# A change to a kernel

A Trainium2 kernel in raw Bass. Each change is traced through the code before it is run; then its result is given, and at the end why.

## The inputs

The reference program's inputs, by name, type and shape:

~~~text
L0_attn_x: float32 [2, 1024, 128]
L0_attn_ln_w: float32 [128]
L0_attn_ln_b: float32 [128]
L0_attn_qkv_w: float32 [384, 128]
L0_attn_qkv_b: float32 [384]
L0_attn_out_w: float32 [128, 128]
L0_attn_out_b: float32 [128]
L0_ffn_gate_w: float32 [128, 64]
L0_ffn_gate_b: float32 [64]
L0_ffn_w1: float32 [64, 128, 512]
L0_ffn_b1: float32 [64, 512]
L0_ffn_w2: float32 [64, 512, 128]
L0_ffn_b2: float32 [64, 128]
L1_attn_W_rvk: float32 [384, 128]
L1_attn_W_out: float32 [128, 128]
L1_attn_time_decay: float32 [128]
L1_attn_time_first: float32 [128]
L1_ffn_Wg: float32 [128, 8]
L1_ffn_W1: float32 [8, 128, 256]
L1_ffn_b1: float32 [8, 256]
L1_ffn_W2: float32 [8, 256, 128]
L1_ffn_b2: float32 [8, 128]
~~~

## The kernel

This version passes the check below. Parts that the changes do not touch are left out, as marked.

~~~python
from contextlib import ExitStack
import concourse.bass as bass
from concourse import mybir
ALU = mybir.AluOpType
ACT = mybir.ActivationFunctionType
AX = mybir.AxisListType.X
F32 = mybir.dt.float32
F16 = mybir.dt.float16
BF16 = mybir.dt.bfloat16
U32 = mybir.dt.uint32
I32 = mybir.dt.int32
P = 128
D = 128
# ... lines 14 to 16 left out
def build(nc, x_d, ln_w_d, ln_b_d, qkv_w_d, qkv_b_d, out_w_d, out_b_d, gate_w_d, gate_b_d, w1_d, b1_d, w2_d, b2_d,
          rvk_w_d, rout_w_d, decay_d, first_d, wg_d, mw1_d, mb1_d, mw2_d, mb2_d, out_d):
    B, N, _ = x_d.shape
    T = B * N
    NT = T // P
    CH = 4
    NC = NT // CH
    BLK = CH * P
    HEADS, HD = 16, 8
    HG = 4
    NHG = HEADS // HG
    NG = NC * NHG
    KT_TILES = N // P
    VW = 16
# ... lines 31 to 39 left out
    EARLY = N // BLK
    PBUF = 4
# ... lines 42 to 64 left out
    with ExitStack() as ctx:
        def sb(name, shape, dt=F32):
            return ctx.enter_context(nc.sbuf_tensor(name, shape, dt))
        def sem(name):
            return ctx.enter_context(nc.semaphore(name))
        RA = sb("region_a", [P, 11776])
        RB = sb("region_b", [P, 20480])
# ... lines 72 to 74 left out
        X = carve(RA, 0, 2048).rearrange("p (t d) -> p t d", d=D)
        QKA = carve(RA, 2048, 4096).rearrange("p (s t d) -> p s t d", s=2, d=D)
        KS = carve(RA, 6144, 1024, F16).rearrange("p (n w d) -> p n w d", w=4, d=HD)
        QS = carve(RA, 7168, 1024, F16).rearrange("p (n w d) -> p n w d", w=4, d=HD)
# ... lines 79 to 81 left out
        RANK = carve(RA, 0, 1536, F16).rearrange("p (k t r) -> p k t r", k=TOPK, r=CAP)
        WHO = carve(RA, 6144, 1536, F16).rearrange("p (k t e) -> p k t e", k=TOPK, e=E0)
        RW = 2816
        ring_w1 = [carve(RA, RW * i, 1024).rearrange("p (e n) -> p e n", e=2) for i in range(RING)]
        ring_w2 = [carve(RA, RW * i + 1024, 1024).rearrange("p (e c d) -> p e c d", e=2, d=D) for i in range(RING)]
# ... lines 87 to 91 left out
        MW2 = carve(RA, 2048, 2048).rearrange("p (e c d) -> p e c d", e=E1, d=D)
        KT = carve(RB, 0, 4096, F16).rearrange("p (g n) -> p g n", g=NHG)
        QT = carve(RB, 4096, 4096, F16).rearrange("p (g n) -> p g n", g=NHG)
        VA = carve(RB, 8192, 4096).rearrange("p (t h w) -> p t h w", h=HEADS, w=VW)
        PR = carve(RB, 12288, 8192).rearrange("p (a j n) -> p a j n", a=PBUF, j=HG)
        HN = carve(RB, 12288, 2048).rearrange("p (t d) -> p t d", d=D)
        XNT = carve(RB, 14336, 1024).rearrange("p (a n) -> p a n", a=2)
        HT = carve(RB, 15360, 1024).rearrange("p (a n) -> p a n", a=2)
        TMPs = [TMP, carve(RB, 16384, 1024)]
        KSs = [KS, carve(RB, 17408, 1024, F16).rearrange("p (n w d) -> p n w d", w=4, d=HD)]
        QSs = [QS, carve(RB, 18432, 1024, F16).rearrange("p (n w d) -> p n w d", w=4, d=HD)]
# ... lines 103 to 107 left out
        BASE = sb("base", [P, NT, D])
        XN = sb("xn", [P, NT, D])
        ident = sb("ident", [P, P])
        ident16 = sb("ident16", [P, P], F16)
        before = sb("before", [P, P], BF16)
        ones = sb("ones", [P, P], BF16)
        iota_e = sb("iota_e", [P, E0])
# ... lines 115 to 122 stand in the diff
        out_b = sb("out_b", [P, D])
        WG = sb("wg", [P, E1])
        MB2 = sb("mb2", [E1, D])
        ST = sb("bn", [P, NT, 6])
# ... lines 127 to 149 left out
        OH = sb("heads_out", [P, NC, CH, NHG, 32])
        OTs = sb("av_out", [P, 2, BLK])
        STG = sb("x1_rows", [P, 2560])
        HB = sb("h_rows", [P, RING, H0])
# ... lines 154 to 156 left out
        Y = MIO[:, RING * P:2 * RING * P].rearrange("p (i d) -> p i d", d=D)
        y_even, y_odd = XN[:].rearrange("p t d -> p (t d)")[:, 0:CH * TOPK * D], sb("y_rows", [P, CH * TOPK * D])[:]
        YGS = [r.rearrange("p (t k d) -> p t k d", k=TOPK, d=D) for r in (y_even, y_odd)]
        KSL = sb("k_split", [P, 1024])
        NL = sb("norms_late", [P, NC - EARLY, 128])
        def halves(words):
            return words.bitcast(F16).rearrange("p (n w d) -> p n w d", w=4, d=HD)
# ... lines 164 to 166 left out
        XN2 = carve(STG, 0, 512).rearrange("p (t d) -> p t d", d=D)
        XN2T = carve(STG, 512, 2048).rearrange("p (c n) -> p c n", c=NC)
        GTT = XN[:].rearrange("p t d -> p (t d)")[:, CH * TOPK * D:CH * TOPK * D + BLK]
        OTT = KSL[:, 0:BLK]
# ... lines 171 to 181 left out
        PP, AA, BB = (HB[:].rearrange("p i n -> p (i n)")[:, (BLK + 1) * i:(BLK + 1) * (i + 1)] for i in range(3))
        NEGW = sb("neg_w", [P, 1])
        ps = [ctx.enter_context(nc.psum_tensor(f"bank{i}", [P, 512], F32)) if i > 3 else None for i in range(8)]
        S = ctx.enter_context(nc.psum_tensor("scores", [P, HG, 512], F32))
# ... lines 186 to 194 stand in the diff
            ot_ps ot_sb x1_ps x1_sb var2_ready std2_ready xn2_ready xn2t_ps xn2t_sb lg2_ps l8_ready p8_exp g_ready
            rvk_ps kx_sb vx_sb er_sb gt_ps gt_sb d_ready d_exp combined first_combined pool_wkv rw_ready decay_exp up2 relu_done down2 acc_done fin_ps fin_sb""".split()
        s = {n: sem(n) for n in names}
        x_in = [sem(f"x_in{c}") for c in range(NC)]
# ... lines 199 to 212 left out
        def _(sp):
            for c in range(NC):
                sp.dma_start(X[:, CH * c:CH * c + CH, :], x_v[:, CH * c:CH * c + CH, :]).then_inc(x_in[c], 16)
            sp.dma_start(WL[:, 3], out_w_d).then_inc(s["w_in"], 16)
            sp.dma_start(qkv_b[:], qkv_b_d.partition_broadcast(P)).then_inc(s["c_in"], 16)
# ... lines 218 to 221 left out
            for dst, src in ((WL1[:, 0:3], rvk_w_d.rearrange("(j p) d -> p j d", p=P)), (WL1[:, 3], rout_w_d),
                             (SMALL[0:16], mb1_d.rearrange("e (c p) -> (e c) p", p=P)),
                             (SMALL[16:17], decay_d.unsqueeze(0)), (SMALL[17:18], first_d.unsqueeze(0))):
                sp.dma_start(dst, src).then_inc(s["w1_in"], 16)
            sp.wait_ge(s["xn_ready"], NC)
# ... lines 227 to 241 left out
            sp.wait_ge(s["late_split"], 2 * (NC - EARLY))
# ... lines 243 to 271 left out
        def _(pool):
            link = chain(pool, "pool_chain")
            g = nc.gpsimd
            link(g.memset(ident[:], 0.0))
            g.affine_select(out=ident[:], in_=ident[:], compare_op=ALU.not_equal, fill=1.0, base=0,
                            pattern=[[-1, P]], channel_multiplier=1).then_inc(s["const_ready"], 1)
            link(g.memset(VA, 0.0))
            g.memset(VA[:, :, :, HD:HD + 1], 1.0).then_inc(s["const_ready"], 1)
            link(g.memset(ident16[:], 0.0))
            g.affine_select(out=ident16[:], in_=ident16[:], compare_op=ALU.not_equal, fill=1.0, base=0,
# ... lines 282 to 284 left out
            g.affine_select(out=before[:], in_=before[:], compare_op=ALU.is_gt, fill=0.0, base=0,
                            pattern=[[1, P]], channel_multiplier=-1)
            g.iota(iota_e[:], [[1, E0]], base=0, channel_multiplier=0, allow_small_or_imprecise_dtypes=True)
            g.iota(TOK[:], [[P, NT]], base=0, channel_multiplier=1, allow_small_or_imprecise_dtypes=True
                   ).then_inc(s["const_ready"], 1)
            pool.wait_ge(s["c_in"], 80)
            def late_squares(c):
                pool.wait_ge(s["qkv_sb"], CH * (c + 1))
                pool.wait_ge(s["nq_ready"], c % 2 + 1)
                qk = QKA[:, :, CH * c:CH * c + CH, :].rearrange("p s t d -> p s (t d)")
                g.tensor_tensor(TMPs[c % 2].rearrange("p (s n) -> p s n", s=2), qk, qk, ALU.mult).then_inc(s["late_in"], 1)
            for c in range(EARLY):
# ... lines 297 to 310 stand in the diff
                g.tensor_tensor(BASE[:, rows, :], X[:, rows, :], XN[:, rows, :], ALU.add).then_inc(s["base_done"], 1)
            for c in range(NC):
                rows = slice(CH * c, CH * c + CH)
                pool.wait_ge(s["base_done"], NC)
                g.tensor_tensor(BASE[:, rows, :], BASE[:, rows, :], out_b[:].unsqueeze(1).to_broadcast([P, CH, D]), ALU.add
# ... lines 316 to 318 left out
            pool.wait_ge(s["late_split"], 2 * (NC - EARLY))
# ... lines 320 to 332 left out
            def combine(c):
                pool.wait_ge(gathered[c], 16 * TOPK * CH)
                chunk = slice(CH * c, CH * c + CH)
                n = (TOPK + 1) * (c - 2)
                y = YGS[c % 2]
                g.tensor_tensor(y, y, GE[:, chunk, :].unsqueeze(3).to_broadcast([P, CH, TOPK, D]), ALU.mult
                                ).then_inc(s["combined"], 1)
                for k in range(TOPK):
                    pool.wait_ge(s["combined"], n + k + 1)
                    g.tensor_tensor(BASE[:, chunk, :], BASE[:, chunk, :], y[:, :, k, :], ALU.add).then_inc(s["combined"], 1)
            def mix(c):
# ... lines 344 to 346 left out
                g.tensor_tensor(D2, KX, PP[:, 1:BLK + 1], ALU.subtract).then_inc(s["pool_wkv"], 1)
                pool.wait_ge(s["d_ready"], 4 * c + 3)
                g.tensor_tensor(F1, PP[:, 0:BLK], PM, ALU.subtract).then_inc(s["pool_wkv"], 1)
# ... lines 350 to 365 left out
            mix(2)
            mix(3)
        @block.scalar
# ... lines 369 to 375 stand in the diff
                a.activation(SD[:, CH * c:CH * c + CH], VE[:, CH * c:CH * c + CH], ACT.Sqrt).then_inc(s["std_ready"], 1)
            def deviations2(n, tiles):
                act.wait_ge(s["hvar_ready"], n)
                a.activation(RH[:, tiles], V2[:, tiles], ACT.Sqrt, bias=EPS[:]).then_inc(s["hstd_ready"], 1)
            def normed_rows(c):
                act.wait_ge(s["hscale_ready"], min(c, 2) + 1)
                for t in range(CH * c, CH * c + CH):
                    last = a.activation(HN[:, t, :], X[:, t, :], ACT.Identity, bias=NB[:, t:t + 1], scale=RH[:, t:t + 1])
                last.then_inc(s["hn_ready"], 1)
            def gate_cols(c):
                act.wait_ge(s["xnt_ps"], c + 1)
                if c >= 2:
                    act.wait_ge(s["lg_ps"], c - 1)
                a.activation(XNT[:, c % 2], ps[c % 2][:], ACT.Copy).then_inc(s["xnt_sb"], 1)
            def qkv_cols(c):
                act.wait_ge(s["hnt_ps"], c + 1)
# ... lines 392 to 397 stand in the diff
                    act.wait_ge(s["nq_ready"], c - 1)
                a.activation(TMPs[c % 2].rearrange("p (s n) -> p s n", s=2),
                             QKA[:, :, CH * c:CH * c + CH, :].rearrange("p s t d -> p s (t d)"), ACT.Square).then_inc(s["sq_ready"], 1)
# ... lines 401 to 415 stand in the diff
            deviations(2)
            normed_rows(0)
# ... lines 418 to 450 stand in the diff
                for h in range(2):
# ... lines 452 to 457 stand in the diff
                                 ).then_inc(s["exp_done"], 1)
            def gelus(G):
                for i in range(RING):
                    act.wait_ge(s["htr_sb"], RING * G + (i + 1))
                    a.activation(HTS[:, i], HTS[:, i], ACT.Gelu).then_inc(s["gelu_done"], 1)
            def sqrt2(c):
                act.wait_ge(s["var2_ready"], c - 1)
                a.activation(SD[:, 0:CH], MV[:, 0:CH, 1], ACT.Sqrt).then_inc(s["std2_ready"], 1)
            def before_norm(c):
# ... lines 467 to 473 stand in the diff
            def keys(c):
                if c:
                    act.wait_ge(s["rw_ready"], c)
                act.wait_ge(s["rvk_ps"], 3 * c + 1)
                a.activation(KX, ps[6][:], ACT.Copy).then_inc(s["kx_sb"], 1)
# ... lines 479 to 481 left out
            def values_in(c):
                act.wait_ge(s["rvk_ps"], 3 * c + 2)
                a.activation(VX, ps[5][:], ACT.Copy).then_inc(s["vx_sb"], 1)
# ... lines 485 to 487 left out
            def gates_cols(c):
                act.wait_ge(s["gt_ps"], c + 1)
                a.activation(GTT[0:E1], ps[5][0:E1], ACT.Copy).then_inc(s["gt_sb"], 1)
# ... lines 491 to 500 left out
            def relus(c, e):
                for k in range(HC1):
# ... lines 503 to 506 left out
                    a.activation(HS[:, e % 2, k], ps[2 * (e % 2) + k][:], ACT.Relu, bias=COL[:, HC1 * e + k:HC1 * e + k + 1]
# ... lines 508 to 547 left out
        def _(dve):
            link = chain(dve, "dve_chain")
            v = nc.vector
            def variances(c):
# ... lines 552 to 558 left out
                v.tensor_scalar(VE[:, CH * c:CH * c + CH], MV[:, CH * c:CH * c + CH, 1], LN_EPS, None, ALU.add).then_inc(s["var_ready"], 1)
            def normalise(c):
                dve.wait_ge(s["std_ready"], c + 1)
# ... lines 562 to 564 left out
                last.then_inc(s["xn_ready"], 1)
            def variances2(tiles):
                link(v.tensor_tensor(V2[:, tiles], MV[:, tiles, 1], RS[:, tiles], ALU.mult))
                v.tensor_tensor(V2[:, tiles], V2[:, tiles], RS[:, tiles], ALU.mult).then_inc(s["hvar_ready"], 1)
            def scales2(n, tiles):
                dve.wait_ge(s["hstd_ready"], n)
                link(v.reciprocal(RH[:, tiles], RH[:, tiles]))
                link(v.tensor_tensor(RH[:, tiles], RH[:, tiles], RS[:, tiles], ALU.mult))
                v.scalar_tensor_tensor(NB[:, tiles], MV[:, tiles, 0], -1.0, RH[:, tiles], ALU.mult, ALU.mult).then_inc(s["hscale_ready"], 1)
# ... lines 574 to 577 left out
            variances2(slice(0, CH))
            variances(2)
            scales2(1, slice(0, CH))
            normalise(1)
            variances2(slice(CH, 2 * CH))
            variances(3)
            scales2(2, slice(CH, 2 * CH))
            normalise(2)
            normalise(3)
            variances2(slice(2 * CH, NT))
            scales2(3, slice(2 * CH, NT))
            def square_sums(c):
# ... lines 590 to 604 stand in the diff
            def split_cols(c, dst, bank, ready, done):
                dve.wait_ge(s[ready], c + 1)
                v.tensor_copy(dst[:, :, BLK * c:BLK * c + BLK], S[:, bank:bank + 2].rearrange("p b n -> p (b n)").bitcast(F16)
                              .rearrange("p (g n) -> p g n", g=NHG)).then_inc(s[done], 1)
            def keys_cols(c):
# ... lines 610 to 615 stand in the diff
                v.reciprocal(NS[:], NS[:]).then_inc(s["inv_ready"], 1)
                dve.wait_ge(s["inv_ready"], c + 1)
                ka = QKA[:, 1, CH * c:CH * c + CH, :].rearrange("p t (h d) -> p (t h) d", d=HD)
                v.tensor_tensor(ka, ka, NS[:, 64:128].unsqueeze(2).to_broadcast([P, CH * HEADS, HD]), ALU.mult).then_inc(s["kn_ready"], 1)
            def low_keys(c):
                dve.wait_ge(s["hi_k"], c + 1)
                k = KSs[c % 2]
                ka = QKA[:, 1, CH * c:CH * c + CH, :].rearrange("p t (h d) -> p (t h) d", d=HD)
                v.tensor_tensor(k[:, :, 1:4:2, :], ka.unsqueeze(2).to_broadcast([P, CH * HEADS, 2, HD]), k[:, :, 0:4:2, :],
                                ALU.subtract).then_inc(s["lo_k"], 1)
            projected(0)
            projected(1)
            square_sums(0)
            projected(2)
# ... lines 630 to 645 stand in the diff
                link(v.tensor_scalar(NL[:], NL[:], NORM_EPS, None, ALU.max))
                link(v.reciprocal(NL[:], NL[:]))
            def late_split(c, si):
                n = CH * HEADS
                parts = {1: (late_k[c - EARLY], slice(0, 4, 2), slice(1, 4, 2)), 0: (late_q[c - EARLY], slice(0, 2), slice(2, 4))}
                dst, hi, lo = parts[si]
                x = QKA[:, si, CH * c:CH * c + CH, :].rearrange("p t (h d) -> p (t h) d", d=HD)
                inv = NL[:, c - EARLY, 64 * si:64 * si + 64].unsqueeze(2).to_broadcast([P, n, HD])
                link(v.tensor_tensor(x, x, inv, ALU.mult))
                x2 = x.unsqueeze(2).to_broadcast([P, n, 2, HD])
                link(v.tensor_copy(dst[:, :, hi, :], x2))
                v.tensor_tensor(dst[:, :, lo, :], x2, dst[:, :, hi, :], ALU.subtract).then_inc(s["late_split"], 1)
            def late_cols(i, c):
                dve.wait_ge(s["late_ps"], i + 1)
                dst = (QT if i % 2 else KT)[:, :, BLK * c:BLK * c + BLK]
                for h in range(2):
                    last = v.tensor_copy(dst[:, 2 * h:2 * h + 2, :], ps[5 + h][:].bitcast(F16).rearrange("p (g n) -> p g n", g=2))
                last.then_inc(s["late_sb"], 1)
            def evacuate(g):
                dve.wait_ge(s["av_done"], KT_TILES * (g + 1))
# ... lines 666 to 668 left out
            def divide(g):
# ... lines 670 to 672 left out
                link(v.reciprocal(sums, o[:, :, :, HD]))
                for t in range(CH):
                    last = v.tensor_tensor(OH[:, g // NHG, t, g % NHG, :].rearrange("p (j d) -> p j d", d=HD), o[:, t, :, 0:HD],
                                           sums[:, t, :].unsqueeze(2).to_broadcast([P, HG, HD]), ALU.mult)
                last.then_inc(s["ep_used"], 1)
# ... lines 678 to 690 stand in the diff
            for k in range(TOPK):
                last = v.tensor_tensor(EQ[:, k], iota_e[:].unsqueeze(1).to_broadcast([P, NT, E0]),
                                       IXF[:, :, k:k + 1].to_broadcast([P, NT, E0]), ALU.is_equal)
            link(last)
            link(v.tensor_tensor(MH[:], EQ[:, 0], EQ[:, 1], ALU.add))
            link(v.tensor_tensor(MH[:], MH[:], EQ[:, 2], ALU.add))
            link(v.memset(MPRE[:, 0, :], 0.0))
            for t in range(1, NT):
                last = v.tensor_tensor(MPRE[:, t, :], MPRE[:, t - 1, :], MH[:, t - 1, :], ALU.add)
# ... lines 700 to 703 left out
            link(v.tensor_reduce(GS[:], GE[:], AX, ALU.add))
            link(v.reciprocal(GS[:], GS[:]))
            link(v.tensor_tensor(GE[:], GE[:], GS[:].unsqueeze(2).to_broadcast([P, NT, TOPK]), ALU.mult))
            def slots():
# ... lines 708 to 710 left out
                for k in range(TOPK):
                    for h in range(2):
                        rows = slice(NT // 2 * h, NT // 2 * (h + 1))
                        last = v.tensor_tensor(tmp[:, rows, :], ps[5 + h][:].rearrange("p (t e) -> p t e", e=E0), EQ[:, k, rows, :], ALU.mult)
                    link(last)
                    link(v.tensor_reduce(POS[:, k, :], tmp, AX, ALU.add))
# ... lines 717 to 719 left out
                link(v.scalar_tensor_tensor(SLF[:], ix, float(CAP), SLF[:], ALU.mult, ALU.add))
                v.tensor_copy(SLG[:], SLF[:]).then_inc(s["ranked"], 1)
            def slot_hots():
                dve.wait_ge(s["ranked"], 1)
                for k in range(TOPK):
                    v.tensor_tensor(RANK[:, k], iota_e[:, 0:CAP].unsqueeze(1).to_broadcast([P, NT, CAP]),
                                    POS[:, k, :].unsqueeze(2).to_broadcast([P, NT, CAP]), ALU.is_equal)
                    v.tensor_tensor(WHO[:, k], EQ[:, k], TOK[:].unsqueeze(2).to_broadcast([P, NT, E0]), ALU.mult)
# ... lines 728 to 746 left out
            def moe_cols(G, i):
# ... lines 748 to 751 left out
                v.tensor_tensor(HTS[:, i].rearrange("p (c e n) -> p c e n", c=HC0, n=CAP), ps[5 + i % 2][:].rearrange("p (c e n) -> p c e n", c=HC0, n=CAP),
                                b1_cols[:, :, first:first + 2].unsqueeze(3).to_broadcast([P, HC0, 2, CAP]), ALU.add).then_inc(s["htr_sb"], 1)
            def moe_y(G):
# ... lines 755 to 758 left out
                v.tensor_tensor(Y, ps[7][:].rearrange("p (i d) -> p i d", d=D), ring_b2, ALU.add).then_inc(s["y_sb"], 1)
            def combine(c):
# ... lines 761 to 763 left out
                for k in range(TOPK):
                    for t in range(CH * c, CH * c + CH):
                        last = v.scalar_tensor_tensor(BASE[:, t, :], YGS[c % 2][:, t - CH * c, k, :], GE[:, t, k:k + 1], BASE[:, t, :], ALU.mult, ALU.add)
# ... lines 767 to 770 left out
            def x1_norm(c):
                chunk = slice(CH * c, CH * c + CH)
# ... lines 773 to 776 left out
                v.tensor_tensor(xs, xs, ps[5][:].rearrange("p (t d) -> p t d", d=D), ALU.add).then_inc(s["x1_sb"], 1)
# ... lines 778 to 784 left out
                if c >= 2:
                    v.tensor_scalar(MV[:, 0:CH, 1], MV[:, 0:CH, 1], LN_EPS, None, ALU.add).then_inc(s["var2_ready"], 1)
            def inverse_root():
                link(v.tensor_scalar(VN[:], MV[:, 0:CH, 1], LN_EPS, None, ALU.add))
                link(v.tensor_scalar(YN[:].bitcast(U32), VN[:].bitcast(U32), 1, None, ALU.logical_shift_right))
                link(v.tensor_scalar(YN[:].bitcast(I32), YN[:].bitcast(I32), -1.0, 1597463007.0, ALU.mult, ALU.add))
                for i in range(3):
                    link(v.scalar_tensor_tensor(TN[:], YN[:], -0.5, YN[:], ALU.mult, ALU.mult))
                    link(v.tensor_tensor(TN[:], TN[:], VN[:], ALU.mult))
                    link(v.scalar_tensor_tensor(YN[:] if i < 2 else RS[:, 0:CH], TN[:], 1.5, YN[:], ALU.add, ALU.mult))
# ... lines 795 to 802 left out
                for t in range(CH):
                    last = v.tensor_scalar(XN2[:, t, :], BASE[:, CH * c + t, :], MV[:, t, 0:1], RS[:, t:t + 1], ALU.subtract, ALU.mult)
                last.then_inc(s["xn2_ready"], 1)
            def attention_rows(c):
# ... lines 807 to 813 stand in the diff
            def keys(c):
                dve.wait_ge(s["rvk_ps"], 3 * c + 1)
                v.tensor_copy(KX, ps[6][:]).then_inc(s["kx_sb"], 1)
# ... lines 817 to 822 left out
            def gates_in(c):
# ... lines 824 to 826 left out
                v.tensor_tensor(L8[:], lg, S4[:].unsqueeze(2).to_broadcast([P, CH, E1]), ALU.subtract).then_inc(s["l8_ready"], 1)
            def gates(c):
                dve.wait_ge(s["p8_exp"], c + 1)
                link(v.tensor_reduce(S4[:], P8[:], AX, ALU.add))
                link(v.reciprocal(S4[:], S4[:]))
                link(v.tensor_tensor(P8[:], P8[:], S4[:].unsqueeze(2).to_broadcast([P, CH, E1]), ALU.mult))
# ... lines 833 to 840 left out
                iota = iota_e[:, 0:E1].unsqueeze(1).to_broadcast([P, CH, E1])
                v.tensor_tensor(g8, iota, I8F[:, :, 0:1].to_broadcast([P, CH, E1]), ALU.is_equal)
                link(v.tensor_tensor(L8[:], iota, I8F[:, :, 1:2].to_broadcast([P, CH, E1]), ALU.is_equal))
                link(v.tensor_tensor(g8, g8, L8[:], ALU.add))
                v.tensor_tensor(g8, g8, P8[:], ALU.mult).then_inc(s["g_ready"], 1)
            def time_mix(c):
                scan = v.tensor_tensor_scan
                dve.wait_ge(s["kx_sb"], c + 1)
                for st, first in ((PP, NEG_BIG), (AA, 0.0), (BB, 0.0)):
                    if (c * BLK) % N == 0:
                        last = v.memset(st[:, 0:1], first)
                    else:
                        last = v.tensor_copy(st[:, 0:1], st[:, BLK:BLK + 1])
                link(last)
                now, new = slice(0, BLK), slice(1, BLK + 1)
                scan(PP[:, new], NEGW[:].to_broadcast([P, BLK]), KX, PP[:, 0:1], ALU.add, ALU.max).then_inc(s["d_ready"], 1)
                dve.wait_ge(s["d_ready"], 4 * c + 1)
                v.scalar_tensor_tensor(D1, PP[:, now], NEGW[:], PP[:, new], ALU.add, ALU.subtract).then_inc(s["d_ready"], 1)
            def time_mix_first(c):
                now = slice(0, BLK)
                v.scalar_tensor_tensor(PM, KX, FIRST, PP[:, now], ALU.add, ALU.max).then_inc(s["d_ready"], 1)
                dve.wait_ge(s["d_ready"], 4 * c + 3)
                v.scalar_tensor_tensor(F2, KX, FIRST, PM, ALU.add, ALU.subtract).then_inc(s["d_ready"], 1)
# ... lines 864 to 894 left out
            def mixed(c):
                dve.wait_ge(s["fin_ps"], c + 1)
                xs = BASE[:, CH * c:CH * c + CH, :]
                v.tensor_tensor(xs, xs, ps[6][:].rearrange("p (t d) -> p t d", d=D), ALU.add).then_inc(s["fin_sb"], 1)
# ... lines 899 to 1016 left out
        def _(pe):
            mm, tr = nc.tensor.matmul, nc.tensor.transpose
            def turn(src, c, bank, ready, done, freed):
                pe.wait_ge(s[ready], c + 1)
                if c >= 2:
                    pe.wait_ge(s[freed], c - 1)
                for j in range(CH):
                    last = tr(ps[bank][:, P * j:P * j + P], src[:, CH * c + j, :], ident[:])
                last.then_inc(s[done], 1)
            def turn_xn(c):
                turn(XN, c, c % 2, "xn_ready", "xnt_ps", "xnt_sb")
            def turn_hn(c):
                turn(HN, c, 2 + c % 2, "hn_ready", "hnt_ps", "ht_sb")
            def project(c):
                pe.wait_ge(s["ht_sb"], c + 1)
                for j in range(CH):
# ... lines 1033 to 1038 stand in the diff
                if c:
                    pe.wait_ge(s["lg_sb"], c)
                for j in range(CH):
                    last = mm(ps[7][:, P * j:P * j + P], XNT[:, c % 2, P * j:P * j + P], gate_w[:].rearrange("p h e -> p (h e)"), start=True, stop=True)
# ... lines 1043 to 1050 stand in the diff
            turn_hn(0)
            turn_xn(1)
            pe.wait_ge(s["wt_sb"], 2)
            pe.wait_ge(s["c_in"], 80)
            for c in range(NC):
                if 1 <= c < NC - 1:
                    turn_hn(c + 1)
                project(c)
                if c == 0:
                    turn_hn(1)
                if c + 2 < NC:
# ... lines 1062 to 1067 stand in the diff
            tr(ps[5][:, 0:18], SMALL[:], ident[0:18, 0:18]).then_inc(s["wt_ps"], 1)
            pe.wait_ge(s["const_ready"], 3)
# ... lines 1070 to 1076 stand in the diff
                        pe.wait_ge(s[freed], c)
                    cols = src.rearrange("p (t g j) w d -> p t g (j w d)", t=CH, g=NHG)
                    for g in range(NHG):
                        dst = S[:, bank + g // 2].bitcast(F16).rearrange("p (g t n) -> p g t n", g=2, t=CH)
# ... lines 1081 to 1086 stand in the diff
                    pe.wait_ge(s["late_sb"], i)
                    pe.wait_ge(s["slot_ready"], 1)
                else:
                    pe.wait_ge(s["ranked"], 1)
                cols = (late_q if i % 2 else late_k)[i // 2].rearrange("p (t g j) w d -> p t g (j w d)", t=CH, g=NHG)
                for g in range(NHG):
                    dst = ps[5 + g // 2][:].bitcast(F16).rearrange("p (g t n) -> p g t n", g=2, t=CH)
                    for t in range(CH):
                        last = tr(dst[:, g % 2, t, :], cols[:, t, g, :], ident16[:])
                last.then_inc(s["late_ps"], 1)
            def scores(n, h, first=False):
                g, st = n // KT_TILES, n % KT_TILES
                c, hg = g // NHG, g % NHG
                keys = slice(N * (c * BLK // N) + P * st, N * (c * BLK // N) + P * st + P)
                if not first:
                    pe.wait_ge(s["exp_done"], 2 * n + (h - 1))
                for j in (2 * h, 2 * h + 1):
                    head = slice(32 * j, 32 * j + 32)
                    last = mm(S[:, j], KT[head, hg, keys], QT[head, hg, BLK * c:BLK * c + BLK], start=True, stop=True)
                last.then_inc(s["qk_ready"], 1)
            def values(n, half):
                g, st = n // KT_TILES, n % KT_TILES
                tile = KT_TILES * (g // NHG * BLK // N) + st
# ... lines 1110 to 1113 left out
                cols = slice(BLK // 2 * half, BLK // 2 * (half + 1))
                for j in range(HG):
                    last = mm(AV[32 * j:32 * j + VW, cols], VA[:, tile, HG * (g % NHG) + j, :], PR[:, st % PBUF, j, cols],
                              start=(st == 0 and half == 0), stop=(st == KT_TILES - 1), skip_group_check=True)
                if half:
                    last.then_inc(s["av_done"], 1)
            def tokens_out(g, y=0):
# ... lines 1121 to 1123 left out
                for t in range(CH):
                    last = tr(ps[7][:, P * t:P * t + P], OTs[:, 1 - g % 2, P * t:P * t + P], ident[:])
                last.then_inc(s["ep_ps"], 1)
            def slots_in(G):
# ... lines 1128 to 1133 left out
                for i in range(RING):
                    last = tr(ps[5][:, P * i:P * i + P], ring_in[i], ident[:])
                last.then_inc(s["bt_ps"], 1)
            def up(G, i):
# ... lines 1138 to 1143 left out
                for e in range(2):
                    last = mm(ps[5 + i % 2][CAP * e:CAP * e + CAP, :], BT[:, P * i + CAP * e:P * i + CAP * e + CAP], ring_w1[i][:, e, :],
                              start=True, stop=True)
                last.then_inc(s["up_done"], 1)
            def hidden(G, i):
# ... lines 1149 to 1153 left out
                cols = HB[:, i].rearrange("p (m c) -> p c m", c=HC0)
                for c in range(HC0):
                    last = tr(ps[5 + i % 2][:, P * c:P * c + P], cols[:, c, :], ident[:])
                last.then_inc(s["htr_ps"], 1)
            def down(G, n, pairs):
                pe.wait_ge(s["ep_used"], tokens_issued(n))
                for i in pairs:
                    pe.wait_ge(s["gelu_done"], RING * G + (i + 1))
                    pe.wait_ge(ring_in_b[i], 16 * G + 16)
                    for c in range(HC0):
                        for e in range(2):
                            last = mm(ps[7][CAP * e:CAP * e + CAP, D * i:D * i + D],
                                      HTS[:, i, P * c + CAP * e:P * c + CAP * e + CAP], ring_w2[i][:, e, c, :],
                                      start=(c == 0), stop=(c == HC0 - 1), skip_group_check=True)
                if RING - 1 in pairs:
# ... lines 1169 to 1174 stand in the diff
                    last = mm(ps[5 + h][:], ones[:], MPRE[:, rows, :].rearrange("p t e -> p (t e)"), start=False, stop=True)
                last.then_inc(s["count_ready"], 1)
            def invert():
                pe.wait_ge(s["slots_ready"], 1)
                pe.wait_ge(s["late_sb"], 1)
                for k in range(TOPK):
                    for t in range(NT):
                        for odd in range(2):
                            last = mm(ps[6][CAP * odd:CAP * odd + CAP, 0:NPAIR], RANK[:, k, t, :], WHO[:, k, t, odd:E0:2],
                                      start=(k == 0 and t == 0), stop=(k == TOPK - 1 and t == NT - 1), skip_group_check=True)
                last.then_inc(s["inverted"], 1)
            def shifts():
                pe.wait_ge(s["b1_in"], 16)
                pe.wait_ge(s["late_sb"], 2 * (NC - EARLY))
                for c in range(HC0):
                    last = tr(ps[5][:, E0 * c:E0 * c + E0], b1_rows[:, c, :], ident[0:E0, 0:E0])
                last.then_inc(s["b1_ps"], 1)
            def attention_cols(c):
                pe.wait_ge(s["ep_used"], NHG * (c + 1))
                if c:
                    pe.wait_ge(s["er_sb"], c)
                for t in range(CH):
                    last = tr(ps[6][:, P * t:P * t + P], OH[:, c, t].rearrange("p g w -> p (g w)"), ident[:])
                last.then_inc(s["ot_ps"], 1)
            def attention_out(c):
                pe.wait_ge(s["ot_sb"], c + 1)
                if c:
                    pe.wait_ge(s["gt_sb"], c)
                for t in range(CH):
                    last = mm(ps[5][:, P * t:P * t + P], OTT[:, P * t:P * t + P], WT[:, 3, :], start=True, stop=True)
                last.then_inc(s["x1_ps"], 1)
            def normed(c):
# ... lines 1207 to 1209 left out
                for t in range(CH):
                    last = tr(ps[6][:, P * t:P * t + P], XN2[:, t, :], ident[:])
                last.then_inc(s["xn2t_ps"], 1)
            def rvk(c, j, bank):
                mm(ps[bank][:], WT[:, j, :], XN2T[:, c, :], start=True, stop=True).then_inc(s["rvk_ps"], 1)
# ... lines 1215 to 1234 left out
            def finish(c):
# ... lines 1236 to 1240 left out
                for t in range(CH):
                    cols = slice(P * t, P * t + P)
                    mm(ps[6][:, cols], RWT[c % 2][:, cols], WT[:, 7, :], start=(t == 0), stop=False, skip_group_check=True)
                for t in range(CH):
                    cols = slice(P * t, P * t + P)
                    last = mm(ps[6][:, cols], GTT[0:E1, cols], MB2[:], start=False, stop=True, skip_group_check=True)
                last.then_inc(s["fin_ps"], 1)
            def tile(n):
                g, st = divmod(n, KT_TILES)
# ... lines 1250 to 1278 left out
                    hidden(G, 3)
                    if G + 1 < ROUNDS:
                        slots_in(G + 1)
            pe.wait_ge(s["kt_sb"], EARLY)
# ... lines 1283 to 1296 stand in the diff
                    late_turn(0)
                if n == 22:
                    invert()
                if n in (25, 27, 29):
# ... lines 1301 to 1327 left out
            def up2(c, e):
                for k in range(HC1):
# ... lines 1330 to 1332 left out
                    mm(ps[2 * (e % 2) + k][:], MW1[:, e, P * k:P * k + P], XN2T[:, c, :], start=True, stop=True).then_inc(s["up2"], 1)
# ... lines 1334 to 1389 left out
~~~

## The check

Each version is built for the chip and then run in the instruction-level simulator with its race detector on. The run must end, and the outputs must be finite and agree with the reference within bounds. A version can fail by a data race, a semaphore race, a deadlock, NaN or inf, wrong values, a read of memory that it has not written, or a refusal by the build. The simulator fills memory that was never written with NaN and refuses most reads of bytes that still belong to an earlier tile.

## Change 1, to the kernel above

~~~diff
--- before.py
+++ after.py
@@ -115,8 +115,8 @@
         WL = TMP[:, 0:4 * P].rearrange("p (j n) -> p j n", n=P)
         WT = sb("w_cols", [P, 8, P])
         SMALL = sb("small_rows", [18, P])
-        LN_ROWS = sb("ln_rows", [2, P])
-        COL = sb("small_cols", [P, 20])
+        LN_ROWS = sb("ln_rows", [3, P])
+        COL = sb("small_cols", [P, 21])
         qkv_b = sb("qkv_b", [P, 3 * D])
         gate_w = sb("gate_w", [P, 2, E0])
         gate_b = sb("gate_b", [P, E0])
@@ -186,9 +186,9 @@
         for i in range(4):
             ps[i] = S[:, i]
         AV = ps[4]
-        DECAY, FIRST, LNW, LNB = (COL[:, 16 + i:17 + i] for i in range(4))
+        DECAY, FIRST, LNW, LNB, VB = (COL[:, 16 + i:17 + i] for i in range(5))
         names = """w_in c_in l1_in mw_in y_out const_ready xn_out base_done pool_chain dve_chain
-            var_ready std_ready xn_ready hvar_ready hstd_ready hscale_ready hn_ready w1_in wt_ps wt_sb xnt_ps xnt_sb hnt_ps ht_sb qkv_ps qkv_sb lg_ps lg_sb
+            var_ready std_ready xn_ready hvar_ready hstd_ready hscale_ready hn_ready w1_in wt_ps wt_sb xnt_ps xnt_sb hnt_ps ht_sb qkv_ps qkv_sb v_sb lg_ps lg_sb
             sq_ready nq_ready ns_ready inv_ready kn_ready qn_ready hi_k hi_q lo_k lo_q kt_ps qt_ps kt_sb qt_sb late_in late_sq late_std late_split late_ps late_sb
             qk_ready exp_done av_done a_evac ep_ps ep_used top_ready gexp_ready mask_ready count_ready slots_ready
             ranked inverted slot_ready b1_in b1_ps b1_sb b2_in bt_ps bt_sb up_done h_sb gelu_done htr_ps htr_sb down_done y_sb
@@ -297,14 +297,13 @@
                 qa = QKA[:, 0, CH * c:CH * c + CH, :].rearrange("p t (h d) -> p (t h) d", d=HD)
                 pool.wait_ge(s["inv_ready"], c + 1)
                 g.tensor_tensor(qa, qa, NS[:, 0:64].unsqueeze(2).to_broadcast([P, CH * HEADS, HD]), ALU.mult).then_inc(s["qn_ready"], 1)
-                if c == EARLY - 1:
-                    late_squares(NC - 1)
                 pool.wait_ge(s["hi_q"], c + 1)
                 qs = QSs[c % 2]
                 g.tensor_tensor(qs[:, :, 2:4, :], qa.unsqueeze(2).to_broadcast([P, CH * HEADS, 2, HD]), qs[:, :, 0:2, :],
                                 ALU.subtract).then_inc(s["lo_q"], 1)
                 if c == 0:
                     late_squares(EARLY)
+                    late_squares(NC - 1)
             pool.wait_ge(s["xn_ready"], NC)
             for c in range(NC):
                 rows = slice(CH * c, CH * c + CH)
@@ -369,7 +368,8 @@
         def _(act):
             a = nc.scalar
             for dst, src in ((WL[:, 0:3], qkv_w_d.rearrange("(j p) d -> p j d", p=P)),
-                             (LN_ROWS[0:1], ln_w_d.unsqueeze(0)), (LN_ROWS[1:2], ln_b_d.unsqueeze(0))):
+                             (LN_ROWS[0:1], ln_w_d.unsqueeze(0)), (LN_ROWS[1:2], ln_b_d.unsqueeze(0)),
+                             (LN_ROWS[2:3], qkv_b_d[2 * D:3 * D].unsqueeze(0))):
                 act.dma_start(dst, src).then_inc(s["w_in"], 16)
             def deviations(c):
                 act.wait_ge(s["var_ready"], c + 1)
@@ -392,6 +392,11 @@
                 if c >= 2:
                     act.wait_ge(s["qkv_ps"], CH * (c - 1))
                 a.activation(HT[:, c % 2], ps[2 + c % 2][:], ACT.Identity, bias=LNB, scale=LNW).then_inc(s["ht_sb"], 1)
+            def value_rows(c):
+                for t in range(CH * c, CH * c + CH):
+                    act.wait_ge(s["qkv_ps"], t + 1)
+                    a.activation(VA[:, t, :, 0:HD], ps[4 + t % 3][:, 2 * D:3 * D].rearrange("p (h d) -> p h d", d=HD), ACT.Copy
+                                 ).then_inc(s["v_sb"], 1)
             def squares(c):
                 act.wait_ge(s["qkv_sb"], CH * (c + 1))
                 if c >= 2:
@@ -401,15 +406,14 @@
             def norms(c):
                 act.wait_ge(s["nq_ready"], c + 1)
                 a.activation(NS[:], NQ[:], ACT.Sqrt).then_inc(s["ns_ready"], 1)
-            def high_halves(c):
-                for si, dst, where, ready, done in ((1, KSs[c % 2], slice(0, 4, 2), "kn_ready", "hi_k"),
-                                                    (0, QSs[c % 2], slice(0, 2), "qn_ready", "hi_q")):
-                    act.wait_ge(s[ready], c + 1)
-                    if c >= 2:
-                        act.wait_ge(s["kt_ps" if si else "qt_ps"], c - 1)
-                    src = QKA[:, si, CH * c:CH * c + CH, :].rearrange("p t (h d) -> p (t h) d", d=HD)
-                    a.activation(dst[:, :, where, :], src.unsqueeze(2).to_broadcast([P, CH * HEADS, 2, HD]), ACT.Copy
-                                 ).then_inc(s[done], 1)
+            def high_keys(c):
+                act.wait_ge(s["kn_ready"], c + 1)
+                src = QKA[:, 1, CH * c:CH * c + CH, :].rearrange("p t (h d) -> p (t h) d", d=HD)
+                a.activation(KSs[c][:, :, 0:4:2, :], src.unsqueeze(2).to_broadcast([P, CH * HEADS, 2, HD]), ACT.Copy).then_inc(s["hi_k"], 1)
+            def high_queries(c):
+                act.wait_ge(s["qn_ready"], c + 1)
+                src = QKA[:, 0, CH * c:CH * c + CH, :].rearrange("p t (h d) -> p (t h) d", d=HD)
+                a.activation(QSs[c][:, :, 0:2, :], src.unsqueeze(2).to_broadcast([P, CH * HEADS, 2, HD]), ACT.Copy).then_inc(s["hi_q"], 1)
             deviations(0)
             deviations(1)
             deviations2(1, slice(0, CH))
@@ -418,33 +422,39 @@
             deviations2(2, slice(CH, 2 * CH))
             deviations(3)
             gate_cols(0)
-            for i, (dst, bank, n) in enumerate(((COL[:, 18:20], 6, 2), (WT[:, 0:4].rearrange("p j n -> p (j n)"), 4, 512))):
+            for i, (dst, bank, n) in enumerate(((COL[:, 18:21], 6, 3), (WT[:, 0:4].rearrange("p j n -> p (j n)"), 4, 512))):
                 act.wait_ge(s["wt_ps"], i + 1)
                 a.activation(dst, ps[bank][:, 0:n], ACT.Copy).then_inc(s["wt_sb"], 1)
             act.wait_ge(s["wt_sb"], 1)
+            act.wait_ge(s["const_ready"], 2)
             qkv_cols(0)
             normed_rows(1)
             deviations2(3, slice(2 * CH, NT))
+            value_rows(0)
             gate_cols(1)
             normed_rows(2)
             qkv_cols(1)
             normed_rows(3)
+            value_rows(1)
+            qkv_cols(2)
             squares(0)
             gate_cols(2)
-            qkv_cols(2)
+            value_rows(2)
             norms(0)
             gate_cols(3)
             squares(1)
             qkv_cols(3)
-            for c in range(EARLY):
-                high_halves(c)
-                if c + 1 < EARLY:
-                    norms(c + 1)
-            act.wait_ge(s["late_sq"], NC - EARLY)
-            a.activation(NL[:], NL[:], ACT.Sqrt).then_inc(s["late_std"], 1)
+            value_rows(3)
+            high_keys(0)
+            high_queries(0)
+            norms(1)
             for i, (dst, bank, n) in enumerate(((WT[:, 4:8].rearrange("p j n -> p (j n)"), 4, 512), (COL[:, 0:18], 5, 18))):
                 act.wait_ge(s["wt_ps"], i + 3)
                 a.activation(dst, ps[bank][:, 0:n], ACT.Copy).then_inc(s["wt_sb"], 1)
+            high_keys(1)
+            act.wait_ge(s["late_sq"], NC - EARLY)
+            a.activation(NL[:], NL[:], ACT.Sqrt).then_inc(s["late_std"], 1)
+            high_queries(1)
             act.wait_ge(s["wt_sb"], 4)
             a.activation(WDEC[:], DECAY, ACT.Exp).then_inc(s["decay_exp"], 1)
             def exps(n, between=None):
@@ -452,6 +462,8 @@
                     if h and between is not None:
                         gelus(between)
                     act.wait_ge(s["qk_ready"], 2 * n + (h + 1))
+                    if n == PBUF - 1 and h == 0:
+                        act.wait_ge(s["qt_ps"], EARLY)
                     if n >= PBUF and h == 0:
                         act.wait_ge(s["av_done"], n - (PBUF - 1))
                     a.activation(PR[:, n % PBUF, 2 * h:2 * h + 2, :], S[:, 2 * h:2 * h + 2, :], ACT.Exp, scale=SCALE
@@ -467,7 +479,7 @@
                 act.wait_ge(s["ot_ps"], c + 1)
                 if c:
                     act.wait_ge(s["x1_ps"], c)
-                a.activation(OTT, ps[6][:], ACT.Copy).then_inc(s["ot_sb"], 1)
+                a.activation(OTT, ps[6][:], ACT.Identity, bias=VB).then_inc(s["ot_sb"], 1)
             def after_norm(c):
                 act.wait_ge(s["xn2t_ps"], c + 1)
                 a.activation(XN2T[:, c], ps[6][:], ACT.Copy).then_inc(s["xn2t_sb"], 1)
@@ -590,15 +602,12 @@
                 dve.wait_ge(s["sq_ready"], c + 1)
                 v.tensor_reduce(NQ[:], TMPs[c % 2].rearrange("p (n d) -> p n d", d=HD), AX, ALU.add).then_inc(s["nq_ready"], 1)
             dve.wait_ge(s["c_in"], 80)
-            dve.wait_ge(s["const_ready"], 2)
             def projected(c):
                 for t in range(CH * c, CH * c + CH):
                     dve.wait_ge(s["qkv_ps"], t + 1)
                     q = ps[4 + t % 3]
                     v.tensor_tensor(QKA[:, :, t, :], q[:, 0:2 * D].rearrange("p (s d) -> p s d", s=2),
-                                    qkv_b[:, 0:2 * D].rearrange("p (s d) -> p s d", s=2), ALU.add)
-                    v.tensor_tensor(VA[:, t, :, 0:HD], q[:, 2 * D:3 * D].rearrange("p (h d) -> p h d", d=HD),
-                                    qkv_b[:, 2 * D:3 * D].rearrange("p (h d) -> p h d", d=HD), ALU.add).then_inc(s["qkv_sb"], 1)
+                                    qkv_b[:, 0:2 * D].rearrange("p (s d) -> p s d", s=2), ALU.add).then_inc(s["qkv_sb"], 1)
                 dve.wait_ge(s["lg_ps"], c + 1)
                 v.tensor_tensor(LG[:, CH * c:CH * c + CH, :], ps[7][:].rearrange("p (t n) -> p t n", n=P)[:, :, 0:E0],
                                 gate_b[:].unsqueeze(1).to_broadcast([P, CH, E0]), ALU.add).then_inc(s["lg_sb"], 1)
@@ -610,6 +619,12 @@
                 split_cols(c, KT, 0, "kt_ps", "kt_sb")
             def queries_cols(c):
                 split_cols(c, QT, 2, "qt_ps", "qt_sb")
+            def next_queries():
+                dve.wait_ge(s["qt_ps"], 2)
+                dst = QT[:, :, BLK:2 * BLK]
+                for h in range(2):
+                    last = v.tensor_copy(dst[:, 2 * h:2 * h + 2, :], ps[5 + h][:].bitcast(F16).rearrange("p (g n) -> p g n", g=2))
+                last.then_inc(s["qt_sb"], 1)
             def unit_length(c):
                 dve.wait_ge(s["ns_ready"], c + 1)
                 link(v.tensor_scalar(NS[:], NS[:], NORM_EPS, None, ALU.max))
@@ -630,16 +645,16 @@
             unit_length(0)
             square_sums(1)
             projected(3)
+            low_keys(0)
+            unit_length(1)
             def late_sums(c):
                 dve.wait_ge(s["late_in"], c - EARLY + 1)
                 v.tensor_reduce(NL[:, c - EARLY, :], TMPs[c % 2].rearrange("p (n d) -> p n d", d=HD), AX, ALU.add).then_inc(s["late_sq"], 1)
-            low_keys(0)
-            unit_length(1)
             keys_cols(0)
             queries_cols(0)
-            low_keys(1)
             late_sums(2)
             late_sums(3)
+            low_keys(1)
             keys_cols(1)
             def late_lengths():
                 dve.wait_ge(s["late_std"], 1)
@@ -678,13 +693,13 @@
             dve.wait_ge(s["kt_sb"], EARLY)
             dve.wait_ge(s["qt_sb"], 1)
             dve.wait_ge(s["const_ready"], 3)
-            queries_cols(1)
             for t in range(NT):
                 last = v.max(MX[:, t, :], LG[:, t, :])
             link(last)
             for t in range(NT):
                 last = v.max_index(IX[:, t, :], MX[:, t, :], LG[:, t, :])
             link(last)
+            next_queries()
             v.tensor_tensor(GE[:], MX[:, :, 0:TOPK], MX[:, :, 0:1].to_broadcast([P, NT, TOPK]), ALU.subtract
                             ).then_inc(s["top_ready"], 1)
             link(v.tensor_copy(IXF[:], IX[:, :, 0:TOPK]))
@@ -807,7 +822,7 @@
                 dve.wait_ge(s["ot_ps"], c + 1)
                 if c:
                     dve.wait_ge(s["x1_ps"], c)
-                v.tensor_copy(OTT, ps[6][:]).then_inc(s["ot_sb"], 1)
+                v.tensor_scalar(OTT, ps[6][:], VB, None, ALU.add).then_inc(s["ot_sb"], 1)
             def normed_cols(c):
                 dve.wait_ge(s["xn2t_ps"], c + 1)
                 v.tensor_copy(XN2T[:, c], ps[6][:]).then_inc(s["xn2t_sb"], 1)
@@ -1033,6 +1048,7 @@
                     t = CH * c + j
                     if t >= 3:
                         pe.wait_ge(s["qkv_sb"], t - 2)
+                        pe.wait_ge(s["v_sb"], t - 2)
                     mm(ps[4 + t % 3][:, 0:3 * D], HT[:, c % 2, P * j:P * j + P], WT[:, 0:3].rearrange("p j n -> p (j n)"),
                        start=True, stop=True).then_inc(s["qkv_ps"], 1)
                 pe.wait_ge(s["xnt_sb"], c + 1)
@@ -1043,8 +1059,8 @@
                 last.then_inc(s["lg_ps"], 1)
             pe.wait_ge(s["const_ready"], 1)
             turn_xn(0)
-            pe.wait_ge(s["w_in"], 16 * 4)
-            tr(ps[6][:, 0:2], LN_ROWS[:], ident[0:2, 0:2]).then_inc(s["wt_ps"], 1)
+            pe.wait_ge(s["w_in"], 16 * 5)
+            tr(ps[6][:, 0:3], LN_ROWS[:], ident[0:3, 0:3]).then_inc(s["wt_ps"], 1)
             for j in range(4):
                 last = tr(ps[4][:, P * j:P * j + P], WL[:, j, :], ident[:])
             last.then_inc(s["wt_ps"], 1)
@@ -1062,6 +1078,7 @@
                     turn_xn(c + 2)
             pe.wait_ge(s["w1_in"], 16 * 5)
             pe.wait_ge(s["qkv_sb"], NT)
+            pe.wait_ge(s["v_sb"], NT)
             for j in range(4):
                 last = tr(ps[4][:, P * j:P * j + P], WL1[:, j, :], ident[:])
             last.then_inc(s["wt_ps"], 1)
@@ -1070,7 +1087,7 @@
             pe.wait_ge(s["ht_sb"], NC)
             for c in range(EARLY):
                 for src, bank, hi, lo, done, freed in ((KSs[c % 2], 0, "hi_k", "lo_k", "kt_ps", "kt_sb"),
-                                                       (QSs[c % 2], 2, "hi_q", "lo_q", "qt_ps", "qt_sb")):
+                                                       (QSs[c % 2], 2, "hi_q", "lo_q", "qt_ps", "qt_sb"))[:2 - c]:
                     pe.wait_ge(s[hi], c + 1)
                     pe.wait_ge(s[lo], c + 1)
                     if c:
@@ -1081,6 +1098,16 @@
                         for t in range(CH):
                             last = tr(dst[:, g % 2, t, :], cols[:, t, g, :], ident16[:])
                     last.then_inc(s[done], 1)
+            def next_queries():
+                pe.wait_ge(s["hi_q"], 2)
+                pe.wait_ge(s["lo_q"], 2)
+                pe.wait_ge(s["wt_sb"], 4)
+                cols = QSs[1].rearrange("p (t g j) w d -> p t g (j w d)", t=CH, g=NHG)
+                for g in range(NHG):
+                    dst = ps[5 + g // 2][:].bitcast(F16).rearrange("p (g t n) -> p g t n", g=2, t=CH)
+                    for t in range(CH):
+                        last = tr(dst[:, g % 2, t, :], cols[:, t, g, :], ident16[:])
+                last.then_inc(s["qt_ps"], 1)
             def late_turn(i):
                 pe.wait_ge(s["late_split"], i + 1)
                 if i:
@@ -1169,6 +1196,7 @@
                     last.then_inc(s["down_done"], 1)
             def counts():
                 pe.wait_ge(s["mask_ready"], 1)
+                pe.wait_ge(s["qt_sb"], EARLY)
                 for h in range(2):
                     rows = slice(NT // 2 * h, NT // 2 * (h + 1))
                     mm(ps[5 + h][:], before[:], MH[:, rows, :].rearrange("p t e -> p (t e)"), start=True, stop=False)
@@ -1283,14 +1311,17 @@
             pe.wait_ge(s["qt_sb"], 1)
             pe.wait_ge(s["lg_sb"], NC)
             scores(0, 0, first=True)
-            pe.wait_ge(s["qt_sb"], EARLY)
             scores(0, 1, first=True)
             scores(1, 0)
             pe.wait_ge(s["l1_in"], 32)
             for n in range(TILES):
                 if n == MOE_FROM:
                     pe.wait_ge(s["late_sb"], 2 * (NC - EARLY))
+                if n + 2 == NHG * KT_TILES:
+                    pe.wait_ge(s["qt_sb"], EARLY)
                 tile(n)
+                if n == 0:
+                    next_queries()
                 if n == 9:
                     counts()
                 if n == 17:
~~~

### Trace

1. Hunks in diff order.
- `LN_ROWS` grows to [3, P], `COL` to [P, 21]; `VB` = `COL[:, 20:21]`; new semaphore `v_sb`.
- Pool: `late_squares(NC - 1)` moves from c = 1 to the end of c = 0.
- ACT: a fourth DMA on `w_in` loads the V bias into `LN_ROWS[2:3]`.
- ACT: new `value_rows(c)` copies `ps[4 + t % 3][:, 2D:3D]` into `VA` and increments `v_sb`.
- ACT: `high_halves` splits into `high_keys` and `high_queries`; its `c >= 2` waits go.
- ACT: program reordered; copy to `COL[:, 18:21]`; `const_ready >= 2` added.
- ACT: `exps` waits `qt_ps >= EARLY` at n = 3; `before_norm` adds `bias=VB`.
- DVE: the `const_ready >= 2` wait goes; `projected` loses the V add, and `qkv_sb` moves to the QK add.
- DVE: new `next_queries` (banks 5, 6 into `QT[:, :, BLK:2*BLK]`); `low_keys` reordered; `queries_cols(1)` removed; `attention_rows` adds `VB`.
- PE: `project` waits `v_sb >= t - 2`; `w_in >= 80`; 3-row transpose; `v_sb >= NT`; the c = 1 queries leave the loop; new `next_queries` writes banks 5, 6; `counts` waits `qt_sb`; the `qt_sb >= EARLY` wait moves into the tile loop.

2. Sizes. `X` has 2048 words with D = 128, so NT = 16 and NC = 4. `late_squares(EARLY)` with `late_sums(2)` and `late_sums(3)` gives EARLY = 2, N = 1024, KT_TILES = 8. SBUF growth is one word per partition in `COL`, so no space sum is needed.

3. `w_in`. SP sends one DMA (`WL[:, 3]`). ACT sent three and now sends four. The total is 5 × 16 = 80, which matches `16 * 5`, the full count of all DMAs on that semaphore. `COL[:, 18:21]` is written by ACT from `ps[6][:, 0:3]` after `wt_ps >= 1`. The later copy into `COL[:, 0:18]` does not touch column 20. ACT's read of `VB` follows `act.wait_ge(s["wt_sb"], 1)`. DVE's read follows `ot_ps`, which PE increments after `pe.wait_ge(s["wt_sb"], 2)`. `VB` is written before both reads.

4. Is the moved bias still the same sum? The attention output is divided by `sums` in `divide`, so the weights add to 1 and a bias on V passes through unchanged. `OH[:, c, t]` is laid out (g, j, d) = head × 8 + d. After the transpose in `attention_cols`, the partition is the V feature, and `VB` holds the bias of that feature. A per-partition fp32 scalar is legal for both `tensor_scalar` and `Identity`. The values agree.

5. The projection banks. PE writes `ps[4 + t % 3][:, 0:384]` and increments `qkv_ps` to t + 1. Before the change one engine read that bank: DVE, twice, in its own queue. Now there are two readers.
- DVE `projected`: `dve.wait_ge(s["qkv_ps"], t + 1)`, then reads `q[:, 0:2 * D]`, columns 0 to 255, all 128 partitions.
- ACT `value_rows`: `act.wait_ge(s["qkv_ps"], t + 1)`, then reads columns 256 to 383 of the same bank, all 128 partitions.

6. Does anything order those two reads? Trip t = 0, bank 4: DVE is past `scales2(3, ...)` and `c_in >= 80`, and waits only on `qkv_ps >= 1`. ACT has run `qkv_cols(0)`, `normed_rows(1)` and `deviations2(3, ...)`, and waits only on `qkv_ps >= 1`. DVE's `scales2(3)` waits `hstd_ready >= 3`, which ACT gives in `deviations2(3)`, the instruction directly before `value_rows(0)`. So DVE enters `projected(0)` after ACT has reached the point of entering `value_rows(0)`, and nothing ACT does inside `value_rows` is waited on by DVE. `v_sb` is waited on only by PE. `value_rows` has no wait on `qkv_sb`.

7. Later trips. t = 1 (bank 5) and t = 2 (bank 6) have the same two waits on `qkv_ps`. For t = 3 (bank 4) PE waits `qkv_sb >= 1` and `v_sb >= 1`, which protects the rewrite against both readers, and then `qkv_ps` = 4 releases ACT and DVE with one increment. Middle trip t = 9 (bank 4): PE waits `qkv_sb >= 7` and `v_sb >= 7`, and both readers wait `qkv_ps >= 10`. Last trip t = 15 (bank 4): both wait `qkv_ps >= 16`. In no trip is ACT's read ordered against DVE's.

8. Is read against read a fault? The Trainium skill, PSUM — Partial Sum Buffer, states that two engines on the same bank and quadrant at once raise `PSUM_COLLISION`. It includes a ScalarE read with a VectorE read, and disjoint columns of the bank, and says colliding readers mostly get wrong data. The kernel is raw Bass, so only semaphores keep the engines apart. The unordered pair is a PSUM bank conflict, first at bank 4, t = 0.

9. Could a deadlock come before it? `project(0)` needs `ht_sb >= 1` (`qkv_cols(0)`) and at t = 3 `v_sb >= 1`. ACT's `normed_rows(1)` needs `hscale_ready >= 2` and `deviations2(3)` needs `hvar_ready >= 3`. Both come from DVE lines before `projected(0)`. ACT reaches `value_rows(0)`. `project(0)` ends with `xnt_sb >= 1`, given by `gate_cols(0)`. PE then runs `turn_hn(1)` and `turn_xn(2)`, which needs `xnt_sb >= 1`. No cycle precedes the conflict.

10. Later ACT order. In c = 1 PE first runs `turn_hn(2)` (`hn_ready >= 3`, `ht_sb >= 1`), and ACT's `normed_rows(2)` needs `hscale_ready >= 3`, given before `projected(0)`. `qkv_cols(2)` waits `hnt_ps >= 3` and `qkv_ps >= 4`, both met. `value_rows(2)` precedes `norms(0)`, and `project(2)` needs `qkv_sb` up to 9 from `projected(2)`, which follows `square_sums(0)`, fed by `squares(0)` before it. This runs through.

11. `VA`. The removed DVE wait on `const_ready >= 2` reappears on ACT before `value_rows(0)`, after the memsets. PE reads `VA` after `pe.wait_ge(s["v_sb"], NT)`.

12. Pool move. `late_squares(3)` overwrites `TMPs[1]` after `nq_ready >= 2`, so `square_sums(1)` has read it. Pool's `qn_ready` = 2 follows, ACT's `high_queries(1)` waits for it, and `lo_q` = 2 follows `hi_q >= 2`. `late_sq >= 2` needs the two `late_in` increments of c = 0. `low_keys(1)` needs `hi_k >= 2`, given before ACT's `late_sq` wait. No cycle.

13. `next_queries`. PE writes banks 5, 6 after `wt_sb >= 4`, when ACT has read `ps[5][:, 0:18]`. DVE reads after `qt_ps >= 2`, and `counts` rewrites after `qt_sb >= 2`. `QSs[1]` lies at RB words 18432 to 19456, inside `PR` slot 3 (12288 + 3 × 2048 = 18432), and the new `qt_ps >= EARLY` wait at n = 3 holds that write. The `qt_sb` wait at n = 30 precedes the chunk 1 scores at n = 32, if `tile(n)` issues scores at most two ahead; the body of `tile` is left out.

14. Weighing. The printed lines show one fault: ACT and DVE read the same PSUM bank and quadrants with no order, on all 16 tiles, starting at bank 4. It comes early, before any place whose lines are left out. The forecast is a failure by PSUM bank conflict, reported as a data race.

Verdict before the run: it fails with a data race (chance of passing: 27 in 100).

### Result

The version failed with a data race.

~~~text
PsumBankConflict: PSUM bank conflict (core 0): DVE READ(bank4) and the earlier Activation READ(bank4) both use PSUM bank 0, partitions 0-31, and nothing orders them: the earlier instruction is Activation instruction #24 and engine DVE is only synchronized with Activation instructions through #23.
Prior Instruction I-633 : ACT Activation wait:S[qkv_ps]>=1 out=[dt.float32@region_b_set+8192:[[20480, 128], [16, 16], [1, 8]]] in=[dt.float32@bank4_set+256:[[512, 128], [1, 128]], 0, 1, 0] func=ActivationFunctionType.Copy  update:S[v_sb]++1
Current Instruction I-1766 : DVE TensorTensor wait:S[qkv_ps]>=1 out=[dt.float32@region_a_set+2048:[[11776, 128], [2048, 2], [1, 128]]] in=[dt.float32@bank4_set:[[512, 128], [1, 256]], dt.float32@qkv_b_set:[[384, 128], [1, 256]]] op=AluOpType.add  update:S[qkv_sb]++1
~~~

## Trying a fix

Steps 5 to 8 found this: I-633 is `value_rows` reading `bank4` from column 256, I-1766 is `projected` reading columns 0 to 255, both released by `qkv_ps` >= 1. The ACT read must follow the DVE read; `qkv_sb` >= t + 1 orders every tile.

~~~diff
--- before.py
+++ after.py
@@ -395,5 +395,5 @@
             def value_rows(c):
                 for t in range(CH * c, CH * c + CH):
-                    act.wait_ge(s["qkv_ps"], t + 1)
+                    act.wait_ge(s["qkv_sb"], t + 1)
                     a.activation(VA[:, t, :, 0:HD], ps[4 + t % 3][:, 2 * D:3 * D].rearrange("p (h d) -> p h d", d=HD), ACT.Copy
                                  ).then_inc(s["v_sb"], 1)
~~~

`qkv_sb` reaches t + 1 only after the DVE read of tile t, and PE rewrites the bank only after `v_sb`, so neither next read can overlap. The new risk is a cycle between ACT and DVE. `squares(0)` precedes `value_rows(2)`, and `norms(0)` and `squares(1)` precede `value_rows(3)`, so DVE gets all it needs. The later reordering, partly left out, could still hide a second fault. Chance of passing: 80 in 100.

The patched version passed the check.

The run bears out that the missing order was the fault: with `value_rows` waiting on `qkv_sb` the version passed. The patched version was not run on a chip. The patch cures the fault, and the V copy stays on ACT. It gives up the overlap of the ACT and DVE reads of one tile; reads of different banks may still overlap. The opposite order, `projected` waiting on `v_sb` >= t + 1, is another place to mend and was not tried.

## Why change 1 failed

The rule stands in the Trainium skill, PSUM — Partial Sum Buffer: two engines on one bank and quadrant collide, reads against reads and disjoint columns included, with status 1004 and mostly wrong data. A run on a chip would be harmed where the reads overlap (not run). Before the change DVE made both reads in its own queue.

The trace in hindsight. Steps 5, 6 and 8 decided it. Step 7's "In no trip is ACT's read ordered against DVE's" also stands: at t = 4, for example, ACT's read follows `normed_rows(2)`, but its `hscale_ready >= 3` is given by `scales2(3, ...)`, before DVE's reads, and so orders nothing after them. The recount of 5 × 16 = 80 and 18432 also holds. Step 13 rested on the left-out body of `tile`; the patched version keeps the moved `qt_sb` wait and passed. Step 14's "before any place whose lines are left out" is false: lines 574 to 577 are left out and run on DVE before `projected(0)`. The run's message still names the two reads that the trace found. The trace named no second fault, and the run showed none.

To carry over. When a raw Bass change moves part of a PSUM evacuation from one engine to another, list every engine that reads or writes each bank and quadrant and check that a semaphore orders them or that they use different banks or different quadrants; disjoint columns and read-only access do not make it safe.
